# A change to a kernel

A Trainium2 kernel in raw Bass. Each change is traced through the code before it is run; then its result is given, and at the end why.

## The inputs

From the reference program:

~~~python
kernel_name = 'mk_seq_preln_d1_jaxref_r8_30e4da'
_drawn_inputs = setup_inputs
def setup_inputs(seed: int=0):
    np.random.seed(seed)
    _w = jnp.asarray
    def _L0_attn_setup():
        import math
        import jax, jax.numpy as jnp
        import numpy as np
        N_EMBD = 128
        N_HEAD = 16
        HEAD_DIM = N_EMBD // N_HEAD
        key = jax.random.key(seed)
        k1, k2, k3, k4, k5 = jax.random.split(key, 5)
        B, T, C = (1, 512, N_EMBD)
        s = 1.0 / math.sqrt(C)
        return {'x': jax.random.normal(k1, (B, T, C), dtype=jnp.float32), 'w_qkv': jax.random.normal(k2, (C, 3 * C), dtype=jnp.float32) * s, 'b_qkv': jnp.zeros((3 * C,), dtype=jnp.float32), 'w_proj': jax.random.normal(k3, (C, C), dtype=jnp.float32) * s, 'b_proj': jnp.zeros((C,), dtype=jnp.float32)}
    _L0_attn_in = _L0_attn_setup()
    def _L0_ffn_setup():
        import jax, jax.numpy as jnp
        import numpy as np
        B, S, D, H, E = (4, 256, 128, 512, 8)
        THRESHOLD = 0.5
        key = jax.random.key(seed)
        ks = jax.random.split(key, 7)
        s_in = 1.0 / np.sqrt(D)
        s_h = 1.0 / np.sqrt(H)
        return {'x': jax.random.normal(ks[0], (B, S, D), dtype=jnp.float32), 'Wg': jax.random.uniform(ks[1], (D, E), jnp.float32, -s_in, s_in), 'bg': jax.random.uniform(ks[2], (E,), jnp.float32, -s_in, s_in), 'W1': jax.random.uniform(ks[3], (E, D, H), jnp.float32, -s_in, s_in), 'b1': jax.random.uniform(ks[4], (E, H), jnp.float32, -s_in, s_in), 'W2': jax.random.uniform(ks[5], (E, H, D), jnp.float32, -s_h, s_h), 'b2': jax.random.uniform(ks[6], (E, D), jnp.float32, -s_h, s_h)}
    _L0_ffn_in = _L0_ffn_setup()
    _d = {'L0_attn_x': _L0_attn_in['x'], 'L0_attn_w_qkv': _L0_attn_in['w_qkv'], 'L0_attn_b_qkv': _L0_attn_in['b_qkv'], 'L0_attn_w_proj': _L0_attn_in['w_proj'], 'L0_attn_b_proj': _L0_attn_in['b_proj'], 'L0_ffn_Wg': _L0_ffn_in['Wg'], 'L0_ffn_bg': _L0_ffn_in['bg'], 'L0_ffn_W1': _L0_ffn_in['W1'], 'L0_ffn_b1': _L0_ffn_in['b1'], 'L0_ffn_W2': _L0_ffn_in['W2'], 'L0_ffn_b2': _L0_ffn_in['b2']}
    _x0 = _d['L0_attn_x']
    _d['L0_attn_x'] = jax.random.normal(jax.random.fold_in(jax.random.key(seed), 1), (8, 512, 128), dtype=_x0.dtype)
    del _x0
    return _d
def setup_inputs(seed=0):
    import zlib
    import numpy as np
    out = dict(_drawn_inputs(seed))
    spreads = {'L0_attn_b_qkv': (0.0, 0.1), 'L0_attn_b_proj': (0.0, 0.1)}
    factors = {}
    for name, (base, spread) in spreads.items():
        noise = np.random.default_rng([zlib.crc32(name.encode()), seed]).standard_normal(out[name].shape)
        drawn = base * np.exp(spread * noise) if base else spread * noise
        out[name] = jnp.asarray(drawn.astype(out[name].dtype))
    for name, factor in factors.items():
        out[name] = (out[name] * factor).astype(out[name].dtype)
    return out
~~~

## The kernel

This version passes the check below. Parts that the changes do not touch are left out, as marked.

~~~python
from contextlib import ExitStack
import numpy as np
import concourse.bass as bass
from concourse import mybir
F32 = mybir.dt.float32
F32R = mybir.dt.float32r
BF16 = mybir.dt.bfloat16
I32 = mybir.dt.int32
ALU = mybir.AluOpType
ACT = mybir.ActivationFunctionType
AX = mybir.AxisListType
BATCH, T, C = 8, 512, 128
HEADS, HD = 16, 8
EXPERTS, HIDDEN = 8, 512
P = 128
TB = T // P
HC = HIDDEN // P
SLOTS = EXPERTS * HC
PAIRS = HEADS // 2
GROUPS, GH = 4, 4
EPS = 1e-5
SCALE = float(HD) ** -0.5
MASKED = -1e38
RSQRT_SEED = 0x5F3759DF
NEWTON = 4
Q_PART = (0, 0, 1, 0, 1, 2)
K_PART = (0, 1, 0, 2, 1, 0)
M_SLOT = 6
STACK_DMAS = 7
MAX_UNITS = ([(3, (j,)) for j in range(GH)] + [(2, (j,)) for j in range(GH)]
             + [(qb, heads) for qb in (1, 0) for heads in ((0, 2), (1, 3))])
EXP_UNITS = []
# ... lines 33 to 36 left out
NMAX, NEXP = len(MAX_UNITS), len(EXP_UNITS)
PT_COL = {piece: u * T + sum((TB - q[1]) * P for q in unit[:n])
          for u, unit in enumerate(EXP_UNITS) for n, piece in enumerate(unit)}
def order_of_work():
    smax = [[("smax", g, u) for u in range(NMAX)] for g in range(GROUPS)]
    sexp = [[("sexp", g, u) for u in range(NEXP)] for g in range(GROUPS)]
    experts = [("z", 0)]
    for s in range(1, SLOTS):
        experts += [("z", s), ("y", s - 1)]
    experts += [("y", SLOTS - 1)]
    experts = iter(experts)
    def mix(main, n):
        out = []
        for k, step in enumerate(main):
            out += [step] + [next(experts) for _ in range((k + 1) * n // len(main)
                                                          - k * n // len(main))]
        return out
    def zipped(a, b):
        out = []
        for n in range(max(len(a), len(b))):
            out += a[n:n + 1] + b[n:n + 1]
        return out
    work = [("xbp",), ("xload",)] + smax[0][:4] + [("gate",)]
    work += mix(smax[0][4:], 6)
    work += mix(smax[1][:4] + [("nm", 0)] + smax[1][4:], 10)
    work += mix(zipped(smax[2][:4] + [("nm", 1)] + smax[2][4:], sexp[0]), 10)
    phase = zipped(smax[3][:4] + [("nm", 2)] + smax[3][4:], sexp[1])
    work += mix(phase[:8] + [("pv", 0)] + phase[8:], 11)
    work += mix([("oT", 0)] + sexp[2][:3] + [("nm", 3), ("pv", 1)] + sexp[2][3:], 6)
    work += [("ln1",)] + mix([("oT", 1)] + sexp[3][:3] + [("pv", 2)] + sexp[3][3:], 6)
    work += mix([("oT", 2), ("xT",), ("pv", 3), ("q",), ("k",), ("oT", 3), ("OT",), ("v",)], 6)
    work += [("stack",), ("proj",), ("ln2",)]
    work += list(experts) + [("x2T",), ("yT",), ("keep",)]
    return work
ORDER = order_of_work()
EXPERT_KINDS = ("gate", "z", "y", "yT")
NEXT_KINDS = ("xload", "ln1", "xT", "q", "k", "v", "stack")
FIRST_PREP = [("ln1",), ("xT",), ("q",), ("k",), ("v",), ("stack",)]
FIRST = [w for w in ORDER if w[0] not in EXPERT_KINDS]
LAST = [w for w in ORDER if w[0] not in NEXT_KINDS]
EXPERT_WORK = [w for w in ORDER if w[0] in EXPERT_KINDS]
V_KINDS = ("xT", "q", "k", "v", "smax", "nm", "oT", "OT", "proj", "x2T")
def turn(work):
    return {w: n for n, w in enumerate(w for w in work if w[0] in V_KINDS)}
CHAIN_NORM = 2 * TB + 4 + 3 * NEWTON
CHAIN_PREP = CHAIN_NORM + 3
CHAIN = CHAIN_PREP + CHAIN_NORM + 1 + 3 * GROUPS + GROUPS
NV_PREP, NV = len(turn(FIRST_PREP)), len(turn(ORDER))
NY = EXPERTS + 1
NBR = SLOTS + EXPERTS
def block_program(nc, x, w_qkv, b_qkv, w_proj, b_proj, w_gate, b_gate, w1, b1, w2, b2, out):
    gates_dram = nc.dram_tensor("gates", [EXPERTS, T], F32).ap()
    with ExitStack() as ctx:
        def sb(name, shape, dt=F32):
            return ctx.enter_context(nc.sbuf_tensor(name, shape, dt))
        def bank(name):
            return ctx.enter_context(nc.psum_tensor(name, [P, T], F32))
        def sem(name):
            return ctx.enter_context(nc.semaphore(name))
        ident = sb("ident", [P, P])
        ident16 = sb("ident16", [P, P], BF16)
        mask16 = sb("mask16", [P, P], BF16)
        zeros16 = sb("zeros16", [P, T], BF16)
# ... lines 100 to 111 left out
        w1_hi = sb("w1_hi", [P, EXPERTS * HIDDEN], F32R)
        w1_lo = sb("w1_lo", [P, EXPERTS * HIDDEN], F32R)
        w2_sb = sb("w2_sb", [P, SLOTS, C])
        b_rows = sb("b_rows", [NBR, P])
        b_cols = sb("b_cols", [P, NBR])
        b1_sb, b2_sb = b_cols[:, 0:SLOTS], b_cols[:, SLOTS:NBR]
        x_in = sb("x_in", [P, TB, C])
        x_bp = sb("x_bp", [P, TB, C])
        xn = sb("xn", [P, TB, C])
# ... lines 121 to 128 left out
        xT = sb("xT", [P, T])
        xT_hi = sb("xT_hi", [P, T], F32R)
        xT_lo = sb("xT_lo", [P, T], F32R)
        parts = sb("parts", [P, 6, T], BF16)
        rest = sb("rest", [P, 2, T])
        stack = sb("stack", [P, PAIRS, 2, T], BF16)
# ... lines 135 to 138 left out
        nmT = sb("nmT", [12, GROUPS, T], BF16)
        pt = sb("pt", [P, 2, NEXP * T])
        o_grp = sb("o_grp", [P, GROUPS, T])
        rden = sb("rden", [P, GROUPS, TB, GH])
        o_tok = sb("o_tok", [P, TB, C])
        oT = sb("oT", [P, T])
        x1 = sb("x1", [P, TB, C])
        x2n = sb("x2n", [P, TB, C])
        x2T = sb("x2T", [P, T])
        x2T_hi = sb("x2T_hi", [P, T], F32R)
        x2T_lo = sb("x2T_lo", [P, T], F32R)
# ... lines 150 to 153 left out
        wb = sb("wb", [P, EXPERTS, T])
        w1_in = wb
        hid = sb("hid", [P, 2, T])
        term = sb("term", [P, 2, T])
        acc = sb("acc", [P, T])
# ... lines 159 to 161 left out
        pv_bank = bank("pv_bank")
        z_bank = [bank("z_bank0"), bank("z_bank1")]
        y_bank = bank("y_bank")
        s_wqkv = sem("s_wqkv")
        s_wgt = sem("s_wgt")
        s_w1 = sem("s_w1")
        s_w2 = sem("s_w2")
        s_brow = sem("s_brow")
        s_bT = sem("s_bT")
        s_const = sem("s_const")
        s_vset = sem("s_vset")
        s_w1hi = sem("s_w1hi")
        s_w1lo = sem("s_w1lo")
        s_x = sem("s_x")
        s_xbp = sem("s_xbp")
        s_dve = sem("s_dve")
# ... lines 178 to 180 left out
        s_part = sem("s_part")
        s_stack = sem("s_stack")
        s_vfull = sem("s_vfull")
        s_vfree = sem("s_vfree")
        s_nm = sem("s_nm")
        s_mrow = [sem(f"s_mrow{g}") for g in range(GROUPS)]
# ... lines 187 to 190 left out
        s_og = sem("s_og")
        s_x2n = sem("s_x2n")
        s_x2T = sem("s_x2T")
# ... lines 194 to 197 left out
        s_gw = sem("s_gw")
        s_gout = sem("s_gout")
        s_wb = [sem("s_wb0"), sem("s_wb1")]
        s_z = sem("s_z")
        s_h = sem("s_h")
        s_y = sem("s_y")
        s_yfree = sem("s_yfree")
        s_acc = sem("s_acc")
        s_yT = sem("s_yT")
        s_out = sem("s_out")
        s_apart = {}
        primed = (s_h, s_y, s_yfree, s_gw, s_gout, s_acc, s_yT, s_out)
        def wait(eng, s, n):
            if not isinstance(n, int) or n > 0:
                eng.wait_ge(s, n + 1 if s in primed else n)
        def wait_apart(eng, s, n):
            if not isinstance(n, int) or n > 0:
                wait(eng, s, n)
                if not isinstance(n, int):
                    eng.sem_inc(s_apart[id(eng)], 1)
# ... lines 218 to 220 left out
        def steps_over_sequences(eng, step):
            step(-1, FIRST_PREP)
            step(0, FIRST)
            with eng.Fori(1, BATCH - 1) as i:
                step(i, ORDER)
            step(BATCH - 1, LAST)
            step(BATCH, EXPERT_WORK)
        def v_count(i):
            return 0 if isinstance(i, int) and i < 0 else NV_PREP + i * NV
        @block.sync
        def _(sp):
# ... lines 232 to 248 left out
            sp.dma_start(b_rows[0:SLOTS, :],
                         b1.rearrange("e (c p) -> (e c) p", p=P)).then_inc(s_brow, 16)
            sp.dma_start(b_rows[SLOTS:NBR, :], b2).then_inc(s_brow, 16)
            sp.dma_start(w1_in[:], w1.rearrange("e d h -> d e h")).then_inc(s_w1, 16)
            sp.dma_start(w2_sb[:], w2.rearrange("e (c p) d -> p (e c) d", p=P)).then_inc(s_w2, 16)
            def step(i, work):
                f, nxt, unit, first = i - 1, i + 1, turn(work), v_count(i)
                for w in work:
                    if w[0] == "gate":
                        wait_apart(sp, s_gw, f + 1)
                        sp.dma_start(gates_dram, g_w[:]).then_inc(s_gout, 16)
                        wait_apart(sp, s_gout, f * 16 + 16)
                        sp.wait_ge(s_w1lo, 1)
                        wait_apart(sp, s_yfree, f * NY)
                        for half, (e0, e1) in enumerate(((0, 2), (2, EXPERTS))):
                            sp.dma_start(wb[:, e0:e1],
                                         gates_dram[e0:e1].rearrange("(a e) t -> a e t", a=1)
                                         .broadcast_to([P, e1 - e0, T])).then_inc(s_wb[half], 16)
                    elif w[0] == "stack":
                        wait_apart(sp, s_part, nxt * 2 + 2)
                        wait_apart(sp, s_efull, nxt * GROUPS * NEXP)
                        if isinstance(i, int) and i < 0:
                            sp.wait_ge(s_const, 11)
                        for s, (a, b) in enumerate(zip(Q_PART, K_PART)):
                            src = parts[:, a:4 + b:3 + b - a, :]
                            sp.dma_start(stack[s::8, :, :, :], src).then_inc(s_stack, 16)
                        sp.dma_start(stack[M_SLOT::8, :, 0, :], zeros16[:]).then_inc(s_stack, 16)
                    elif w[0] == "nm":
                        g = w[1]
                        wait_apart(sp, s_vfree, first + unit[w] + 1)
                        for par in range(2):
                            r = 64 * par + M_SLOT
                            sp.dma_start(stack[r:r + 17:8, 2 * g:2 * g + 2, 0, :],
                                         nmT[6 * par:6 * par + 6, g, :]).then_inc(s_mrow[g], 16)
                    elif w[0] == "xload":
                        wait_apart(sp, s_xn, i * TB + TB)
                        wait_apart(sp, s_xbp, i + 1)
                        src = x_v[nxt] if isinstance(nxt, int) else \
                            x_v[bass.ds(nxt, 1)].rearrange("a p t c -> (a p) t c")
                        sp.dma_start(x_in[:], src).then_inc(s_x, 16)
                    elif w[0] == "yT":
                        wait_apart(sp, s_yfree, f * NY + NY)
                        dst = out_v[f] if isinstance(f, int) else \
                            out_v[bass.ds(f, 1)].rearrange("a p t c -> (a p) t c")
                        sp.dma_start(dst, o_sb[:]).then_inc(s_out, 16)
# ... lines 294 to 296 left out
        def _(pool):
            s_apart[id(pool)] = sem("s_apart_pool")
            g = nc.gpsimd
            g.memset(ident[:], 0.0).then_inc(s_const, 1)
            g.memset(ident16[:], 0.0).then_inc(s_const, 1)
            g.memset(mask16[:], 0.0).then_inc(s_const, 1)
            g.memset(zeros16[:], 0.0).then_inc(s_const, 1)
            g.memset(stack[:, :, 0, :], 0.0).then_inc(s_const, 1)
            g.memset(stack[:, :, 1, :], 1.0).then_inc(s_const, 1)
            g.memset(v_sb[:], 0.0).then_inc(s_const, 1)
            pool.wait_ge(s_const, 7)
            g.memset(v_sb[:, :, :, HD:HD + 1], 1.0).then_inc(s_const, 1)
            for m in (ident, ident16):
                g.affine_select(out=m[:], in_=m[:], compare_op=ALU.not_equal, fill=1.0, base=0,
                                pattern=[[-1, P]], channel_multiplier=1).then_inc(s_const, 1)
            g.affine_select(out=mask16[:], in_=mask16[:], compare_op=ALU.is_ge, fill=MASKED,
                            base=0, pattern=[[-1, P]], channel_multiplier=1).then_inc(s_const, 1)
            pool.wait_ge(s_w1hi, 1)
            g.tensor_tensor(w1_lo[:], w1_in[:].rearrange("p e h -> p (e h)"),
                            w1_hi[:].bitcast(F32), ALU.subtract).then_inc(s_w1lo, 1)
            def step(i, work):
                f = i - 1
                for w in work:
                    if w[0] == "xbp":
                        wait(pool, s_x, i * 16 + 16)
                        if isinstance(i, int) and i == 0:
                            pool.wait_ge(s_wqkv, 6 * 16)
                        wait(pool, s_vfree, v_count(i))
                        g.tensor_tensor(x_bp[:], x_in[:],
                                        bp[:].rearrange("p (a c) -> p a c", a=1)
                                        .broadcast_to([P, TB, C]), ALU.add).then_inc(s_xbp, 1)
                    elif w[0] == "sexp":
                        _, grp, u = w
                        n = grp * NEXP + u
                        wait_apart(pool, s_exp, i * GROUPS * NEXP + n + 1)
                        cols = [PT_COL[piece] for piece in EXP_UNITS[u]]
                        step_ = cols[1] - cols[0] if len(cols) > 1 else P
                        a = pt[:, grp % 2, cols[0]:cols[0] + step_ * (len(cols) - 1) + P]
                        if len(cols) > 1:
                            a = pt[:, grp % 2, u * T:(u + 1) * T]
                            if step_ == 2 * P:
                                a = a.rearrange("p (a c) -> p a c", a=2)[:, :, 0:P]
                            else:
                                a = a.rearrange("p (a c) -> p a c", a=4)[:, 0::3, :]
                        else:
                            a = a.rearrange("p (a c) -> p a c", a=1)
                        g.affine_select(out=a, in_=a, compare_op=ALU.is_ge, fill=0.0, base=0,
                                        pattern=[[0, len(cols)], [1, P]],
                                        channel_multiplier=-1).then_inc(s_mask, 1)
                    elif w[0] == "y" and w[1] % HC == HC - 1 and w[1] >= HC:
                        e = w[1] // HC
                        wait(pool, s_yfree, f * NY + 1 + e)
                        n = f * (EXPERTS - 1) + e - 1
                        if e > 1:
                            wait(pool, s_acc, n)
                        else:
                            wait(pool, s_yT, f)
                        g.tensor_tensor(acc[:], term[:, 0, :] if e == 1 else acc[:],
                                        term[:, e % 2, :], ALU.add).then_inc(s_acc, 1)
            steps_over_sequences(pool, step)
        @block.scalar
        def _(act):
            sc = nc.scalar
            act.wait_ge(s_w1, 16)
            sc.activation(w1_hi[:], w1_in[:].rearrange("p e h -> p (e h)"),
                          ACT.Copy).then_inc(s_w1hi, 1)
            def step(i, work):
                f, nxt, unit, first = i - 1, i + 1, turn(work), v_count(i)
                for w in work:
                    kind = w[0]
                    if kind == "gate":
                        wait(act, s_gate, f + 1)
                        wait(act, s_gw, f)
                        sc.activation(g_tanh[:], y_bank[0:EXPERTS, :], ACT.Tanh, scale=0.5,
                                      bias=hbg[:]).then_inc(s_gtanh, 1)
                    elif kind in ("q", "k"):
                        qk = int(kind == "k")
                        wait(act, s_vfull, first + unit[w] + 1)
                        wait(act, s_stack, nxt * 16 * STACK_DMAS)
                        sc.activation(parts[:, 3 * qk, :], v_bank[unit[w] % 2][:], ACT.Identity,
                                      bias=bqk[:, qk:qk + 1]).then_inc(s_part0, 1)
                    elif kind == "z":
                        s = w[1]
                        wait(act, s_z, f * SLOTS + s + 1)
                        wait(act, s_y, f * SLOTS + max(s - 1, 0))
                        sc.activation(hid[:, s % 2, :], z_bank[s % 2][:], ACT.Relu,
                                      bias=b1_sb[:, s:s + 1]).then_inc(s_h, 1)
                    elif kind == "sexp":
                        _, grp, u = w
                        n = grp * NEXP + u
                        wait(act, s_efull, i * GROUPS * NEXP + n + 1)
                        if u == 0:
                            wait(act, s_pv, i * GROUPS + grp - 1 if grp else i * GROUPS)
                        sc.activation(pt[:, grp % 2, u * T:(u + 1) * T], e_bank[n % 2][:],
                                      ACT.Exp, scale=SCALE).then_inc(s_exp, 1)
                    elif kind == "pv":
                        grp = w[1]
                        wait(act, s_pv, i * GROUPS + grp + 1)
                        sc.activation(o_grp[:, grp, :], pv_bank[:], ACT.Copy).then_inc(s_og, 1)
                    elif kind == "keep":
                        wait(act, s_vfree, first + unit[("proj",)] + 1)
                        wait(act, s_yfree, i * NY)
                        sc.activation(x1_old[:], x1[:], ACT.Copy).then_inc(s_x1old, 1)
            steps_over_sequences(act, step)
        @block.vector
        def _(dve):
# ... lines 403 to 413 left out
                def chained(ins):
                    ins.then_inc(s_dve, 1)
                    chain[0] += 1
                def settle(how=wait):
                    how(dve, s_dve, base[0] + chain[0])
# ... lines 419 to 458 left out
            def step(i, work):
# ... lines 460 to 462 left out
                for w in work:
# ... lines 464 to 489 left out
                    elif kind in ("q", "k"):
                        qk = int(kind == "k")
                        wait(dve, s_part0, nxt * 2 + qk + 1)
                        v.scalar_tensor_tensor(out=rest[:, qk, :], in0=b[:],
                                               scalar=bqk[:, qk:qk + 1], in1=parts[:, 3 * qk, :],
                                               op0=ALU.add, op1=ALU.subtract).then_inc(s_vfree, 1)
                        wait(dve, s_vfree, unit + 1)
                        wait(dve, s_stack, nxt * 16 * STACK_DMAS)
                        v.tensor_copy(parts[:, 3 * qk + 1, :], rest[:, qk, :]).then_inc(s_dve, 1)
                        chain[0] += 1
                        wait(dve, s_dve, base[0] + chain[0])
                        v.tensor_tensor(parts[:, 3 * qk + 2, :], rest[:, qk, :],
                                        parts[:, 3 * qk + 1, :], ALU.subtract).then_inc(s_part, 1)
                    elif kind == "v":
                        wait(dve, s_pv, nxt * GROUPS)
                        if isinstance(i, int) and i < 0:
                            dve.wait_ge(s_const, 8)
# ... lines 507 to 538 left out
                    elif kind == "nm":
                        grp = w[1]
                        wait(dve, s_mrow[grp], i * 32)
                        v.tensor_copy(nmT[:, grp, :], b[:].bitcast(BF16)[0:12, 0:T])\
                            .then_inc(s_vfree, 1)
                    elif kind == "oT":
                        grp = w[1]
# ... lines 546 to 565 left out
                    elif kind == "x2T":
                        wait(dve, s_z, i * SLOTS)
                        v.tensor_copy(x2T[:], b[:]).then_inc(s_vfree, 1)
                        wait(dve, s_vfree, unit + 1)
                        v.tensor_copy(x2T_hi[:], x2T[:]).then_inc(s_dve, 1)
                        chain[0] += 1
                        wait(dve, s_dve, base[0] + chain[0])
                        v.tensor_tensor(x2T_lo[:], x2T[:], x2T_hi[:].bitcast(F32),
                                        ALU.subtract).then_inc(s_x2T, 1)
                    elif kind == "y" and w[1] % HC == HC - 1:
                        e = w[1] // HC
                        wait(dve, s_y, f * SLOTS + w[1] + 1)
                        if e in (0, 2):
                            wait(dve, s_wb[e // 2], f * 16 + 16)
                        wait(dve, s_acc, f * (EXPERTS - 1) + (max(e - 2, 1) if e > 1 else 0))
                        v.scalar_tensor_tensor(out=term[:, e % 2, :], in0=y_bank[:],
                                               scalar=b2_sb[:, e:e + 1], in1=wb[:, e, :],
                                               op0=ALU.add, op1=ALU.mult).then_inc(s_yfree, 1)
                    elif kind == "yT":
                        wait(dve, s_yT, f + 1)
# ... lines 586 to 595 left out
        def _(pe):
            mm = nc.tensor.matmul
            def split_matmul(dst, hi, lo, x_hi, x_lo):
                mm(dst, hi, x_lo, start=True, stop=False)
                mm(dst, lo, x_hi, start=False, stop=False)
                return mm(dst, hi, x_hi, start=False, stop=True)
            def four_transposes(dst, src, identity):
                for t in range(TB):
                    last = nc.tensor.transpose(dst[:, t * P:(t + 1) * P], src(t), identity)
                return last
            pe.wait_ge(s_const, 11)
            pe.wait_ge(s_brow, 32)
            nc.tensor.transpose(y_bank[:, 0:NBR], b_rows[:], ident[0:NBR, 0:NBR]).then_inc(s_bT, 1)
            pe.wait_ge(s_vset, 10)
            def step(i, work):
                f, nxt, units, first = i - 1, i + 1, turn(work), v_count(i)
                for w in work:
# ... lines 613 to 617 left out
                    if kind == "gate":
                        wait(pe, s_x2T, f + 1)
                        wait(pe, s_yfree, f * NY)
                        split_matmul(y_bank[:], wg_hi[:], wg_lo[:], x2T_hi[:],
                                     x2T_lo[:]).then_inc(s_gate, 1)
# ... lines 623 to 685 left out
                    elif kind == "oT":
                        grp = w[1]
                        wait(pe, s_og, i * GROUPS + grp + 1)
                        four_transposes(b, lambda t: o_grp[:, grp, t * P:(t + 1) * P],
# ... lines 690 to 702 left out
                    elif kind == "z":
                        s = w[1]
                        if s == 0:
                            if not isinstance(i, int) or i == 1:
                                pe.wait_ge(s_w1lo, 1)
                        wait(pe, s_h, f * SLOTS + max(s - 1, 0))
# ... lines 709 to 711 left out
                    elif kind == "y":
                        s = w[1]
                        wait(pe, s_h, f * SLOTS + s + 1)
# ... lines 715 to 718 left out
                        mm(y_bank[:], w2_sb[:, s, :], hid[:, s % 2, :], start=(s % HC == 0),
                           stop=(s % HC == HC - 1)).then_inc(s_y, 1)
                    elif kind == "yT":
                        wait(pe, s_acc, f * (EXPERTS - 1) + EXPERTS - 1)
                        wait(pe, s_yfree, f * NY + EXPERTS)
                        four_transposes(y_bank, lambda t: acc[:, t * P:(t + 1) * P],
                                        ident[:]).then_inc(s_yT, 1)
            pe.wait_ge(s_w2, 16)
            steps_over_sequences(pe, step)
_INS = ["L0_attn_x", "L0_attn_w_qkv", "L0_attn_b_qkv", "L0_attn_w_proj", "L0_attn_b_proj",
        "L0_ffn_Wg", "L0_ffn_bg", "L0_ffn_W1", "L0_ffn_b1", "L0_ffn_W2", "L0_ffn_b2"]
def kernel(**inputs):
# ... lines 731 to 734 left out
    for name in _INS:
        a = np.ascontiguousarray(inputs[name])
        arrays[f"in_{name}"] = a
        args.append(nc.dram_tensor(f"in_{name}", a.shape, mybir.dt.from_np(a.dtype),
                                   kind="ExternalInput").ap())
    out = nc.dram_tensor("out_x", (BATCH, T, C), F32, kind="ExternalOutput").ap()
# ... lines 741 to 744 left out
~~~

## The check

Each version is built for the chip and then run in the instruction-level simulator with its race detector on. The run must end, and the outputs must be finite and agree with the reference within bounds. A version can fail by a data race, a semaphore race, a deadlock, NaN or inf, wrong values, a read of memory that it has not written, or a refusal by the build. The simulator fills memory that was never written with NaN and refuses most reads of bytes that still belong to an earlier tile.

## Change 1, to the kernel above

~~~diff
--- before.py
+++ after.py
@@ -37,19 +37,25 @@
 NMAX, NEXP = len(MAX_UNITS), len(EXP_UNITS)
 PT_COL = {piece: u * T + sum((TB - q[1]) * P for q in unit[:n])
           for u, unit in enumerate(EXP_UNITS) for n, piece in enumerate(unit)}
+def low_products(s):
+    last = s % HC == HC - 1
+    return [("ylo", s)] + ([("term", s // HC)] if last else [])
 def order_of_work():
     smax = [[("smax", g, u) for u in range(NMAX)] for g in range(GROUPS)]
     sexp = [[("sexp", g, u) for u in range(NEXP)] for g in range(GROUPS)]
-    experts = [("z", 0)]
-    for s in range(1, SLOTS):
-        experts += [("z", s), ("y", s - 1)]
-    experts += [("y", SLOTS - 1)]
+    experts = [[("z", 0)]]
+    for s in range(SLOTS):
+        if s:
+            experts += [low_products(s - 1)]
+        experts += [[("z", s + 1), ("lo", s)]] if s + 1 < SLOTS else [[("lo", s)]]
+        experts += [[("yhi", s)]]
     experts = iter(experts)
     def mix(main, n):
         out = []
         for k, step in enumerate(main):
-            out += [step] + [next(experts) for _ in range((k + 1) * n // len(main)
-                                                          - k * n // len(main))]
+            out += [step]
+            for _ in range((k + 1) * n // len(main) - k * n // len(main)):
+                out += next(experts)
         return out
     def zipped(a, b):
         out = []
@@ -57,19 +63,22 @@
             out += a[n:n + 1] + b[n:n + 1]
         return out
     work = [("xbp",), ("xload",)] + smax[0][:4] + [("gate",)]
-    work += mix(smax[0][4:], 6)
-    work += mix(smax[1][:4] + [("nm", 0)] + smax[1][4:], 10)
-    work += mix(zipped(smax[2][:4] + [("nm", 1)] + smax[2][4:], sexp[0]), 10)
+    work += mix(smax[0][4:], 9)
+    work += mix(smax[1][:4] + [("nm", 0)] + smax[1][4:], 15)
+    work += mix(zipped(smax[2][:4] + [("nm", 1)] + smax[2][4:], sexp[0]), 14)
     phase = zipped(smax[3][:4] + [("nm", 2)] + smax[3][4:], sexp[1])
-    work += mix(phase[:8] + [("pv", 0)] + phase[8:], 11)
-    work += mix([("oT", 0)] + sexp[2][:3] + [("nm", 3), ("pv", 1)] + sexp[2][3:], 6)
-    work += [("ln1",)] + mix([("oT", 1)] + sexp[3][:3] + [("pv", 2)] + sexp[3][3:], 6)
-    work += mix([("oT", 2), ("xT",), ("pv", 3), ("q",), ("k",), ("oT", 3), ("OT",), ("v",)], 6)
+    work += mix(phase[:8] + [("pv", 0)] + phase[8:], 15)
+    work += mix([("oT", 0)] + sexp[2][:3] + [("nm", 3), ("pv", 1)] + sexp[2][3:], 9)
+    work += [("ln1",)] + mix([("oT", 1)] + sexp[3][:3] + [("pv", 2)] + sexp[3][3:], 9)
+    work += mix([("oT", 2), ("xT",), ("pv", 3), ("q",), ("k",), ("oT", 3), ("OT",), ("v",)], 13)
     work += [("stack",), ("proj",), ("ln2",)]
-    work += list(experts) + [("x2T",), ("yT",), ("keep",)]
+    for item in experts:
+        work += item
+    ylo, term = low_products(SLOTS - 1)
+    work += [ylo, ("x2T",), term, ("yT",), ("keep",)]
     return work
 ORDER = order_of_work()
-EXPERT_KINDS = ("gate", "z", "y", "yT")
+EXPERT_KINDS = ("gate", "z", "lo", "yhi", "ylo", "term", "yT")
 NEXT_KINDS = ("xload", "ln1", "xT", "q", "k", "v", "stack")
 FIRST_PREP = [("ln1",), ("xT",), ("q",), ("k",), ("v",), ("stack",)]
 FIRST = [w for w in ORDER if w[0] not in EXPERT_KINDS]
@@ -83,6 +92,7 @@
 CHAIN = CHAIN_PREP + CHAIN_NORM + 1 + 3 * GROUPS + GROUPS
 NV_PREP, NV = len(turn(FIRST_PREP)), len(turn(ORDER))
 NY = EXPERTS + 1
+WB = EXPERTS // 2
 NBR = SLOTS + EXPERTS
 def block_program(nc, x, w_qkv, b_qkv, w_proj, b_proj, w_gate, b_gate, w1, b1, w2, b2, out):
     gates_dram = nc.dram_tensor("gates", [EXPERTS, T], F32).ap()
@@ -96,7 +106,6 @@
         ident = sb("ident", [P, P])
         ident16 = sb("ident16", [P, P], BF16)
         mask16 = sb("mask16", [P, P], BF16)
-        zeros16 = sb("zeros16", [P, T], BF16)
         wqkv_in = sb("wqkv_in", [P, 3 * C])
         wqk_hi = sb("wqk_hi", [P, 2, C], F32R)
         wqk_lo = sb("wqk_lo", [P, 2, C], F32R)
@@ -111,7 +120,8 @@
         hbg = sb("hbg", [EXPERTS, 1])
         w1_hi = sb("w1_hi", [P, EXPERTS * HIDDEN], F32R)
         w1_lo = sb("w1_lo", [P, EXPERTS * HIDDEN], F32R)
-        w2_sb = sb("w2_sb", [P, SLOTS, C])
+        w2_hi = sb("w2_hi", [P, SLOTS * C], F32R)
+        w2_lo = sb("w2_lo", [P, SLOTS * C], F32R)
         b_rows = sb("b_rows", [NBR, P])
         b_cols = sb("b_cols", [P, NBR])
         b1_sb, b2_sb = b_cols[:, 0:SLOTS], b_cols[:, SLOTS:NBR]
@@ -130,30 +140,31 @@
         xT_hi = sb("xT_hi", [P, T], F32R)
         xT_lo = sb("xT_lo", [P, T], F32R)
         parts = sb("parts", [P, 6, T], BF16)
-        rest = sb("rest", [P, 2, T])
+        rest = sb("rest", [P, T])
         stack = sb("stack", [P, PAIRS, 2, T], BF16)
         v_sb = sb("v_sb", [P, TB, HEADS, 32])
         rowmax = sb("rowmax", [P, GROUPS, TB, 2, 2])
         nm16 = sb("nm16", [P, GROUPS, TB, 2, 3, 2], BF16)
         nmr = sb("nmr", [P, GROUPS, TB, 2, 2])
-        nmT = sb("nmT", [12, GROUPS, T], BF16)
+        nmT = sb("nmT", [12, 2, T], BF16)
         pt = sb("pt", [P, 2, NEXP * T])
-        o_grp = sb("o_grp", [P, GROUPS, T])
+        w1_in, w2_in = pt[:, 0, 0:EXPERTS * HIDDEN], pt[:, 1, 0:SLOTS * C]
+        o_grp = sb("o_grp", [P, 2, T])
         rden = sb("rden", [P, GROUPS, TB, GH])
         o_tok = sb("o_tok", [P, TB, C])
         oT = sb("oT", [P, T])
         x1 = sb("x1", [P, TB, C])
-        x2n = sb("x2n", [P, TB, C])
-        x2T = sb("x2T", [P, T])
+        x2n = xn
         x2T_hi = sb("x2T_hi", [P, T], F32R)
         x2T_lo = sb("x2T_lo", [P, T], F32R)
         x1_old = sb("x1_old", [P, TB, C])
         g_tanh = sb("g_tanh", [EXPERTS, T])
         g_prob = sb("g_prob", [EXPERTS, T])
         g_w = sb("g_w", [EXPERTS, T])
-        wb = sb("wb", [P, EXPERTS, T])
-        w1_in = wb
-        hid = sb("hid", [P, 2, T])
+        wb = sb("wb", [P, WB, T])
+        h_hi = sb("h_hi", [P, 2, T], F32R)
+        h_all = sb("h_all", [P, T])
+        h_lo = sb("h_lo", [P, 2, T], F32R)
         term = sb("term", [P, 2, T])
         acc = sb("acc", [P, T])
         o_sb = sb("o_sb", [P, TB, C])
@@ -170,8 +181,8 @@
         s_bT = sem("s_bT")
         s_const = sem("s_const")
         s_vset = sem("s_vset")
-        s_w1hi = sem("s_w1hi")
-        s_w1lo = sem("s_w1lo")
+        s_whi = sem("s_whi")
+        s_wlo = sem("s_wlo")
         s_x = sem("s_x")
         s_xbp = sem("s_xbp")
         s_dve = sem("s_dve")
@@ -190,23 +201,25 @@
         s_pv = sem("s_pv")
         s_og = sem("s_og")
         s_x2n = sem("s_x2n")
-        s_x2T = sem("s_x2T")
         s_x1old = sem("s_x1old")
         s_gate = sem("s_gate")
         s_gtanh = sem("s_gtanh")
         s_gprob = sem("s_gprob")
         s_gw = sem("s_gw")
         s_gout = sem("s_gout")
-        s_wb = [sem("s_wb0"), sem("s_wb1")]
+        s_wb = sem("s_wb")
         s_z = sem("s_z")
-        s_h = sem("s_h")
-        s_y = sem("s_y")
+        s_hhi = sem("s_hhi")
+        s_hall = sem("s_hall")
+        s_hlo = sem("s_hlo")
+        s_yhi = sem("s_yhi")
+        s_ylo = sem("s_ylo")
         s_yfree = sem("s_yfree")
         s_acc = sem("s_acc")
         s_yT = sem("s_yT")
         s_out = sem("s_out")
         s_apart = {}
-        primed = (s_h, s_y, s_yfree, s_gw, s_gout, s_acc, s_yT, s_out)
+        primed = (s_hhi, s_hall, s_hlo, s_yhi, s_ylo, s_yfree, s_gw, s_gout, s_acc, s_yT, s_out)
         def wait(eng, s, n):
             if not isinstance(n, int) or n > 0:
                 eng.wait_ge(s, n + 1 if s in primed else n)
@@ -249,8 +262,10 @@
             sp.dma_start(b_rows[0:SLOTS, :],
                          b1.rearrange("e (c p) -> (e c) p", p=P)).then_inc(s_brow, 16)
             sp.dma_start(b_rows[SLOTS:NBR, :], b2).then_inc(s_brow, 16)
-            sp.dma_start(w1_in[:], w1.rearrange("e d h -> d e h")).then_inc(s_w1, 16)
-            sp.dma_start(w2_sb[:], w2.rearrange("e (c p) d -> p (e c) d", p=P)).then_inc(s_w2, 16)
+            sp.dma_start(w1_in.rearrange("p (e h) -> p e h", e=EXPERTS),
+                         w1.rearrange("e d h -> d e h")).then_inc(s_w1, 16)
+            sp.dma_start(w2_in.rearrange("p (s d) -> p s d", s=SLOTS),
+                         w2.rearrange("e (c p) d -> p (e c) d", p=P)).then_inc(s_w2, 16)
             def step(i, work):
                 f, nxt, unit, first = i - 1, i + 1, turn(work), v_count(i)
                 for w in work:
@@ -258,28 +273,30 @@
                         wait_apart(sp, s_gw, f + 1)
                         sp.dma_start(gates_dram, g_w[:]).then_inc(s_gout, 16)
                         wait_apart(sp, s_gout, f * 16 + 16)
-                        sp.wait_ge(s_w1lo, 1)
                         wait_apart(sp, s_yfree, f * NY)
-                        for half, (e0, e1) in enumerate(((0, 2), (2, EXPERTS))):
-                            sp.dma_start(wb[:, e0:e1],
-                                         gates_dram[e0:e1].rearrange("(a e) t -> a e t", a=1)
-                                         .broadcast_to([P, e1 - e0, T])).then_inc(s_wb[half], 16)
+                        sp.dma_start(wb[:], gates_dram[0:WB].rearrange("(a e) t -> a e t", a=1)
+                                     .broadcast_to([P, WB, T])).then_inc(s_wb, 16)
+                    elif w == ("term", WB - 1):
+                        wait_apart(sp, s_yfree, f * NY + WB)
+                        sp.dma_start(wb[:], gates_dram[WB:].rearrange("(a e) t -> a e t", a=1)
+                                     .broadcast_to([P, WB, T])).then_inc(s_wb, 16)
                     elif w[0] == "stack":
                         wait_apart(sp, s_part, nxt * 2 + 2)
                         wait_apart(sp, s_efull, nxt * GROUPS * NEXP)
                         if isinstance(i, int) and i < 0:
-                            sp.wait_ge(s_const, 11)
+                            sp.wait_ge(s_const, 10)
                         for s, (a, b) in enumerate(zip(Q_PART, K_PART)):
                             src = parts[:, a:4 + b:3 + b - a, :]
                             sp.dma_start(stack[s::8, :, :, :], src).then_inc(s_stack, 16)
-                        sp.dma_start(stack[M_SLOT::8, :, 0, :], zeros16[:]).then_inc(s_stack, 16)
+                        sp.dma_start(stack[M_SLOT::8, :, 0, :],
+                                     stack[M_SLOT + 1::8, :, 0, :]).then_inc(s_stack, 16)
                     elif w[0] == "nm":
                         g = w[1]
                         wait_apart(sp, s_vfree, first + unit[w] + 1)
                         for par in range(2):
                             r = 64 * par + M_SLOT
                             sp.dma_start(stack[r:r + 17:8, 2 * g:2 * g + 2, 0, :],
-                                         nmT[6 * par:6 * par + 6, g, :]).then_inc(s_mrow[g], 16)
+                                         nmT[6 * par:6 * par + 6, g % 2, :]).then_inc(s_mrow[g], 16)
                     elif w[0] == "xload":
                         wait_apart(sp, s_xn, i * TB + TB)
                         wait_apart(sp, s_xbp, i + 1)
@@ -300,20 +317,22 @@
             g.memset(ident[:], 0.0).then_inc(s_const, 1)
             g.memset(ident16[:], 0.0).then_inc(s_const, 1)
             g.memset(mask16[:], 0.0).then_inc(s_const, 1)
-            g.memset(zeros16[:], 0.0).then_inc(s_const, 1)
             g.memset(stack[:, :, 0, :], 0.0).then_inc(s_const, 1)
             g.memset(stack[:, :, 1, :], 1.0).then_inc(s_const, 1)
             g.memset(v_sb[:], 0.0).then_inc(s_const, 1)
-            pool.wait_ge(s_const, 7)
+            pool.wait_ge(s_const, 6)
             g.memset(v_sb[:, :, :, HD:HD + 1], 1.0).then_inc(s_const, 1)
             for m in (ident, ident16):
                 g.affine_select(out=m[:], in_=m[:], compare_op=ALU.not_equal, fill=1.0, base=0,
                                 pattern=[[-1, P]], channel_multiplier=1).then_inc(s_const, 1)
             g.affine_select(out=mask16[:], in_=mask16[:], compare_op=ALU.is_ge, fill=MASKED,
                             base=0, pattern=[[-1, P]], channel_multiplier=1).then_inc(s_const, 1)
-            pool.wait_ge(s_w1hi, 1)
-            g.tensor_tensor(w1_lo[:], w1_in[:].rearrange("p e h -> p (e h)"),
-                            w1_hi[:].bitcast(F32), ALU.subtract).then_inc(s_w1lo, 1)
+            pool.wait_ge(s_whi, 1)
+            g.tensor_tensor(w1_lo[:], w1_in, w1_hi[:].bitcast(F32),
+                            ALU.subtract).then_inc(s_wlo, 1)
+            pool.wait_ge(s_whi, 2)
+            g.tensor_tensor(w2_lo[:], w2_in, w2_hi[:].bitcast(F32),
+                            ALU.subtract).then_inc(s_wlo, 1)
             def step(i, work):
                 f = i - 1
                 for w in work:
@@ -343,12 +362,11 @@
                         g.affine_select(out=a, in_=a, compare_op=ALU.is_ge, fill=0.0, base=0,
                                         pattern=[[0, len(cols)], [1, P]],
                                         channel_multiplier=-1).then_inc(s_mask, 1)
-                    elif w[0] == "y" and w[1] % HC == HC - 1 and w[1] >= HC:
-                        e = w[1] // HC
+                    elif w[0] == "term" and 1 <= w[1] < EXPERTS - 1:
+                        e = w[1]
                         wait(pool, s_yfree, f * NY + 1 + e)
-                        n = f * (EXPERTS - 1) + e - 1
                         if e > 1:
-                            wait(pool, s_acc, n)
+                            wait(pool, s_acc, f * (EXPERTS - 2) + e - 1)
                         else:
                             wait(pool, s_yT, f)
                         g.tensor_tensor(acc[:], term[:, 0, :] if e == 1 else acc[:],
@@ -358,8 +376,9 @@
         def _(act):
             sc = nc.scalar
             act.wait_ge(s_w1, 16)
-            sc.activation(w1_hi[:], w1_in[:].rearrange("p e h -> p (e h)"),
-                          ACT.Copy).then_inc(s_w1hi, 1)
+            sc.activation(w1_hi[:], w1_in, ACT.Copy).then_inc(s_whi, 1)
+            act.wait_ge(s_w2, 16)
+            sc.activation(w2_hi[:], w2_in, ACT.Copy).then_inc(s_whi, 1)
             def step(i, work):
                 f, nxt, unit, first = i - 1, i + 1, turn(work), v_count(i)
                 for w in work:
@@ -378,21 +397,28 @@
                     elif kind == "z":
                         s = w[1]
                         wait(act, s_z, f * SLOTS + s + 1)
-                        wait(act, s_y, f * SLOTS + max(s - 1, 0))
-                        sc.activation(hid[:, s % 2, :], z_bank[s % 2][:], ACT.Relu,
-                                      bias=b1_sb[:, s:s + 1]).then_inc(s_h, 1)
+                        wait(act, s_yhi, f * SLOTS + max(s - 1, 0))
+                        sc.activation(h_hi[:, s % 2, :], z_bank[s % 2][:], ACT.Relu,
+                                      bias=b1_sb[:, s:s + 1]).then_inc(s_hhi, 1)
+                        wait(act, s_hlo, f * SLOTS + s)
+                        sc.activation(h_all[:], z_bank[s % 2][:], ACT.Relu,
+                                      bias=b1_sb[:, s:s + 1]).then_inc(s_hall, 1)
                     elif kind == "sexp":
                         _, grp, u = w
                         n = grp * NEXP + u
                         wait(act, s_efull, i * GROUPS * NEXP + n + 1)
                         if u == 0:
                             wait(act, s_pv, i * GROUPS + grp - 1 if grp else i * GROUPS)
+                            if isinstance(i, int) and i == 0 and grp < 2:
+                                act.wait_ge(s_wlo, 2)
                         sc.activation(pt[:, grp % 2, u * T:(u + 1) * T], e_bank[n % 2][:],
                                       ACT.Exp, scale=SCALE).then_inc(s_exp, 1)
                     elif kind == "pv":
                         grp = w[1]
                         wait(act, s_pv, i * GROUPS + grp + 1)
-                        sc.activation(o_grp[:, grp, :], pv_bank[:], ACT.Copy).then_inc(s_og, 1)
+                        if grp > 1:
+                            wait(act, s_vfull, first + unit[("oT", grp - 2)] + 1)
+                        sc.activation(o_grp[:, grp % 2, :], pv_bank[:], ACT.Copy).then_inc(s_og, 1)
                     elif kind == "keep":
                         wait(act, s_vfree, first + unit[("proj",)] + 1)
                         wait(act, s_yfree, i * NY)
@@ -490,20 +516,21 @@
                     elif kind in ("q", "k"):
                         qk = int(kind == "k")
                         wait(dve, s_part0, nxt * 2 + qk + 1)
-                        v.scalar_tensor_tensor(out=rest[:, qk, :], in0=b[:],
+                        wait(dve, s_part, nxt * 2 + qk)
+                        v.scalar_tensor_tensor(out=rest[:], in0=b[:],
                                                scalar=bqk[:, qk:qk + 1], in1=parts[:, 3 * qk, :],
                                                op0=ALU.add, op1=ALU.subtract).then_inc(s_vfree, 1)
                         wait(dve, s_vfree, unit + 1)
                         wait(dve, s_stack, nxt * 16 * STACK_DMAS)
-                        v.tensor_copy(parts[:, 3 * qk + 1, :], rest[:, qk, :]).then_inc(s_dve, 1)
+                        v.tensor_copy(parts[:, 3 * qk + 1, :], rest[:]).then_inc(s_dve, 1)
                         chain[0] += 1
                         wait(dve, s_dve, base[0] + chain[0])
-                        v.tensor_tensor(parts[:, 3 * qk + 2, :], rest[:, qk, :],
+                        v.tensor_tensor(parts[:, 3 * qk + 2, :], rest[:],
                                         parts[:, 3 * qk + 1, :], ALU.subtract).then_inc(s_part, 1)
                     elif kind == "v":
                         wait(dve, s_pv, nxt * GROUPS)
                         if isinstance(i, int) and i < 0:
-                            dve.wait_ge(s_const, 8)
+                            dve.wait_ge(s_const, 7)
                         v.tensor_tensor(v_sb[:, :, :, 0:HD],
                                         b[:].rearrange("p (t h d) -> p t h d", t=TB, d=HD),
                                         bv[:].rearrange("p (a h d) -> p a h d", a=1, d=HD)
@@ -538,8 +565,8 @@
                             v.tensor_tensor(part[2], r, part[1], ALU.subtract).then_inc(s_nm, 1)
                     elif kind == "nm":
                         grp = w[1]
-                        wait(dve, s_mrow[grp], i * 32)
-                        v.tensor_copy(nmT[:, grp, :], b[:].bitcast(BF16)[0:12, 0:T])\
+                        wait(dve, s_mrow[(grp + 2) % GROUPS], i * 32 + (32 if grp > 1 else 0))
+                        v.tensor_copy(nmT[:, grp % 2, :], b[:].bitcast(BF16)[0:12, 0:T])\
                             .then_inc(s_vfree, 1)
                     elif kind == "oT":
                         grp = w[1]
@@ -565,21 +592,28 @@
                         layernorm(x1, x2n, s_x2n)
                     elif kind == "x2T":
                         wait(dve, s_z, i * SLOTS)
-                        v.tensor_copy(x2T[:], b[:]).then_inc(s_vfree, 1)
-                        wait(dve, s_vfree, unit + 1)
-                        v.tensor_copy(x2T_hi[:], x2T[:]).then_inc(s_dve, 1)
+                        v.tensor_copy(x2T_hi[:], b[:]).then_inc(s_dve, 1)
                         chain[0] += 1
                         wait(dve, s_dve, base[0] + chain[0])
-                        v.tensor_tensor(x2T_lo[:], x2T[:], x2T_hi[:].bitcast(F32),
-                                        ALU.subtract).then_inc(s_x2T, 1)
-                    elif kind == "y" and w[1] % HC == HC - 1:
-                        e = w[1] // HC
-                        wait(dve, s_y, f * SLOTS + w[1] + 1)
-                        if e in (0, 2):
-                            wait(dve, s_wb[e // 2], f * 16 + 16)
-                        wait(dve, s_acc, f * (EXPERTS - 1) + (max(e - 2, 1) if e > 1 else 0))
+                        v.tensor_tensor(x2T_lo[:], b[:], x2T_hi[:].bitcast(F32),
+                                        ALU.subtract).then_inc(s_vfree, 1)
+                    elif kind == "lo":
+                        s = w[1]
+                        wait(dve, s_hall, f * SLOTS + s + 1)
+                        wait(dve, s_ylo, f * SLOTS + max(s - 1, 0))
+                        v.tensor_tensor(h_lo[:, s % 2, :], h_all[:], h_hi[:, s % 2, :].bitcast(F32),
+                                        ALU.subtract).then_inc(s_hlo, 1)
+                    elif kind == "term":
+                        e = w[1]
+                        wait(dve, s_ylo, f * SLOTS + (e + 1) * HC)
+                        if e % WB == 0:
+                            wait(dve, s_wb, f * 32 + 16 * (e // WB + 1))
+                        if e == 1:
+                            wait(dve, s_yT, f)
+                        else:
+                            wait(dve, s_acc, f * (EXPERTS - 2) + (max(e - 2, 1) if e else 0))
                         v.scalar_tensor_tensor(out=term[:, e % 2, :], in0=y_bank[:],
-                                               scalar=b2_sb[:, e:e + 1], in1=wb[:, e, :],
+                                               scalar=b2_sb[:, e:e + 1], in1=wb[:, e % WB, :],
                                                op0=ALU.add, op1=ALU.mult).then_inc(s_yfree, 1)
                     elif kind == "yT":
                         wait(dve, s_yT, f + 1)
@@ -603,7 +637,7 @@
                 for t in range(TB):
                     last = nc.tensor.transpose(dst[:, t * P:(t + 1) * P], src(t), identity)
                 return last
-            pe.wait_ge(s_const, 11)
+            pe.wait_ge(s_const, 10)
             pe.wait_ge(s_brow, 32)
             nc.tensor.transpose(y_bank[:, 0:NBR], b_rows[:], ident[0:NBR, 0:NBR]).then_inc(s_bT, 1)
             pe.wait_ge(s_vset, 10)
@@ -616,7 +650,7 @@
                         b = v_bank[units[w] % 2]
                         wait(pe, s_vfree, first + max(units[w] - 1, 0))
                     if kind == "gate":
-                        wait(pe, s_x2T, f + 1)
+                        wait(pe, s_vfree, first)
                         wait(pe, s_yfree, f * NY)
                         split_matmul(y_bank[:], wg_hi[:], wg_lo[:], x2T_hi[:],
                                      x2T_lo[:]).then_inc(s_gate, 1)
@@ -686,7 +720,7 @@
                     elif kind == "oT":
                         grp = w[1]
                         wait(pe, s_og, i * GROUPS + grp + 1)
-                        four_transposes(b, lambda t: o_grp[:, grp, t * P:(t + 1) * P],
+                        four_transposes(b, lambda t: o_grp[:, grp % 2, t * P:(t + 1) * P],
                                         ident[:]).then_inc(s_vfull, 1)
                     elif kind == "OT":
                         wait(pe, s_vfree, unit)
@@ -703,27 +737,36 @@
                     elif kind == "z":
                         s = w[1]
                         if s == 0:
-                            if not isinstance(i, int) or i == 1:
-                                pe.wait_ge(s_w1lo, 1)
-                        wait(pe, s_h, f * SLOTS + max(s - 1, 0))
+                            pe.wait_ge(s_wlo, 2)
+                        wait(pe, s_hall, f * SLOTS + max(s - 1, 0))
                         split_matmul(z_bank[s % 2][:], w1_hi[:, s * P:(s + 1) * P],
                                      w1_lo[:, s * P:(s + 1) * P], x2T_hi[:],
                                      x2T_lo[:]).then_inc(s_z, 1)
-                    elif kind == "y":
+                    elif kind == "yhi":
                         s = w[1]
-                        wait(pe, s_h, f * SLOTS + s + 1)
+                        wait(pe, s_hhi, f * SLOTS + s + 1)
                         if s == 0:
                             wait(pe, s_gtanh, f + 1)
                         elif s % HC == 0:
                             wait(pe, s_yfree, f * NY + s // HC)
-                        mm(y_bank[:], w2_sb[:, s, :], hid[:, s % 2, :], start=(s % HC == 0),
-                           stop=(s % HC == HC - 1)).then_inc(s_y, 1)
+                        mm(y_bank[:], w2_lo[:, s * C:(s + 1) * C], h_hi[:, s % 2, :],
+                           start=(s % HC == 0), stop=False)
+                        mm(y_bank[:], w2_hi[:, s * C:(s + 1) * C], h_hi[:, s % 2, :],
+                           start=False, stop=False).then_inc(s_yhi, 1)
+                    elif kind == "ylo":
+                        s = w[1]
+                        wait(pe, s_hlo, f * SLOTS + s + 1)
+                        mm(y_bank[:], w2_hi[:, s * C:(s + 1) * C], h_lo[:, s % 2, :],
+                           start=False, stop=(s % HC == HC - 1)).then_inc(s_ylo, 1)
                     elif kind == "yT":
-                        wait(pe, s_acc, f * (EXPERTS - 1) + EXPERTS - 1)
+                        wait(pe, s_acc, (f + 1) * (EXPERTS - 2))
                         wait(pe, s_yfree, f * NY + EXPERTS)
-                        four_transposes(y_bank, lambda t: acc[:, t * P:(t + 1) * P],
-                                        ident[:]).then_inc(s_yT, 1)
-            pe.wait_ge(s_w2, 16)
+                        for t in range(TB):
+                            cols = slice(t * P, (t + 1) * P)
+                            mm(y_bank[:, cols], acc[:, cols], ident[:], start=True, stop=False)
+                            last = mm(y_bank[:, cols], term[:, (EXPERTS - 1) % 2, cols], ident[:],
+                                      start=False, stop=True)
+                        last.then_inc(s_yT, 1)
             steps_over_sequences(pe, step)
 _INS = ["L0_attn_x", "L0_attn_w_qkv", "L0_attn_b_qkv", "L0_attn_w_proj", "L0_attn_b_proj",
         "L0_ffn_Wg", "L0_ffn_bg", "L0_ffn_W1", "L0_ffn_b1", "L0_ffn_W2", "L0_ffn_b2"]
~~~

### Trace

1. The hunks, in order.
- `order_of_work`: expert items become `z`, `lo`, `yhi`, `ylo`, `term`; the mix counts and the tail change; `EXPERT_KINDS` follows.
- Tiles: `zeros16` and `x2T` go. `w2_sb` becomes `w2_hi`/`w2_lo`. `rest` is halved. `nmT` and `o_grp` get two slots, `wb` gets four experts. `w1_in`/`w2_in` alias `pt`, `x2n` aliases `xn`, and `hid` becomes `h_hi`, `h_all`, `h_lo`.
- Semaphores: `s_whi`, `s_wlo`, one `s_wb`, `s_hhi`, `s_hall`, `s_hlo`, `s_yhi`, `s_ylo`; `s_x2T` goes; `primed` is updated.
- sync: weight loads into `pt`, `wb` in two trips, the row-6 clearing source, `nmT` slots.
- gpsimd: `s_const` total, `w2_lo`, `acc` for e = 1..6.
- scalar: weight high parts, two Relu per `z`, guards on `pt` and `o_grp`.
- vector: `rest`, `nmT`, `x2T`, `lo`, `term`.
- tensor: gate wait, `s_wlo`, `yhi`/`ylo`, and `yT` by matmul.

2. Item count. The list holds 1 + 2·32 + 31 = 96 items. The mixes take 9+15+14+15+9+9+13 = 84, leaving 12, so `next(experts)` never runs dry. `low_products(31)` returns exactly two entries, `("ylo", 31)` and `("term", 7)`, for the tail. This closes.

3. Space. Per partition in KiB: -1 (`zeros16`), +16 (`w2`), -2, -2, -4, -2, -2, -8, +6 gives +1. Some tiles are in left-out lines, so the total cannot be formed; growth is 1024 bytes.

4. Weights in `pt`. `w1_in` needs 4096 columns of `pt[:, 0]`. A group has 4·(4+3+2+1)·128 = 5120 exponent columns, so NEXP·512 is at least 5120 if the units cover them. Could `sexp` overwrite the raw weights too early? Its first writes of each half are at i = 0, grp 0 and 1, behind `act.wait_ge(s_wlo, 2)`. `s_wlo` reaches 2 only after both subtractions, which wait on both `s_whi` copies. PE waits `s_wlo` 2 at `z` 0, so removing the `s_w2` wait loses nothing. Closed.

5. `s_const`. Memsets give 6, the ones column 7, the three selects 10. The printed waits become 6, 7 and 10, all reachable. Row 7 of `stack` plane 0 is the new zero source: the stacking DMAs write rows 0 to 5 modulo 8, the clearing writes 6, and `nm` writes 6, 14, 22 plus 64·par. Row 7 therefore keeps its memset zero, and the first use waits for 10. Closed.

6. Hidden chunks. For s = 2, `h_hi[0]` was read by `yhi` 0 and `lo` 0. ACT waits `s_yhi` 1, and its own `z` 1 already waited `s_hlo` 1. `h_all` is rewritten only after `s_hlo` f·32+s. PE `z` 2 waits `s_hall` 1, after both Relu reads of bank 0. ScalarE's queue is strict FIFO by the Trainium skill's PSUM page, so the later Relu's `s_hall` follows the first Relu. `h_lo[0]` for s = 2 waits `s_ylo` 1. At s = 0 each of these waits covers the whole previous sequence; at s = 31 the counts are 30 (`s_yhi`), 31 (`s_hlo`) and 30 (`s_ylo`). Is there a cycle between ACT `z(s)` and DVE `lo(s-1)`? `lo(s-1)` needs `s_hall` s, given by `z(s-1)`, and an older `ylo`. No cycle.

7. `y_bank`. For s = 0..3 the order on PE is `yhi`, `ylo`, and `start=True` appears only at s % 4 = 0. `yhi` 4 waits `s_yfree` f·9+1, after term 0. `z` goes to other banks. In `yT`, each 128-column group is finished before the next `start=True`; by the PSUM page `first_mm` clears bits and not data, so finished columns stay. Closed.

8. Terms. `s_acc` now rises 6 per sequence. Term 2 waits f·6+1, term 3 f·6+1, term 7 f·6+5; term 0 waits f·6 and term 1 waits `s_yT` f, after PE's read of `term[1]`. `yT` waits (f+1)·6 and `s_yfree` f·9+8. For `wb`, the second load waits f·9+4, after terms 0..3; term 4 waits f·32+32. The next write of `gates_dram` follows `s_gw`, behind a gate that waited for all terms. Closed.

9. Shared tiles. `nm` 2 waits `s_mrow[0]` at i·32+32, `nm` 0 waits `s_mrow[2]` at i·32. `pv` 2 waits for the `oT` 0 transposes; `pv` 0 of the next sequence follows older PE transposes through `s_pv`. `rest` waits on the preceding `s_part`. For `xn`, `ln2` follows `proj`, which follows `xT` on PE, and the next `ln1` follows DVE's `x2T`. The inside of `layernorm` is left out. The printed order shows no overlap.

10. The gate wait. `s_x2T` at f+1 is replaced by `wait(pe, s_vfree, first)`, with `first = v_count(i)` = NV_PREP + i·NV. `x2T` is the last V kind of a step and now increments `s_vfree` on its second instruction. At i = 1, step -1 gave NV_PREP and step 0 ran `FIRST`, which drops only expert kinds, none of them in `V_KINDS`: NV increments. The wait is met exactly by `x2T`. Trips i = 2..7 follow steps that run `ORDER`, also NV each, so they are met.

11. Does i = 8 have the same sum? Step 7 runs `LAST = [w for w in ORDER if w[0] not in NEXT_KINDS]`. `NEXT_KINDS` contains `xT`, `q`, `k` and `v`, and all four are in `V_KINDS`. Each appears once in `ORDER`, so step 7 gives only NV - 4 increments. Then `step(BATCH, EXPERT_WORK)` starts with the gate at i = 8 and waits for NV_PREP + 8·NV. The total ever given is NV_PREP + 7·NV + NV - 4, four short.

12. Could anything else supply four? `EXPERT_WORK` has no V kind, and its printed vector branches increment `s_hlo` and `s_yfree`, not `s_vfree`. The per-step count must be exactly one per V unit, since consumers wait on `first + unit[w] + 1` and Pool's `xbp` waits on `v_count(i)`. `s_vfree` is not in `primed`, so no offset enters. Before the change no instruction of step 8 used `v_count(8)`: `xbp` is not in `EXPERT_WORK`, and the V-unit waits do not occur there. The new gate line is its first use.

13. Consequence. PE stops at the gate of the last sequence. `s_gate` never reaches 8, so ACT waits at tanh, `g_w` is not made, SP waits on `s_gw`, and every later expert item waits on PE. The last sequence's output is never stored. This holds on every schedule. No earlier fault was found in the printed lines, so the forecast is a hang in the final expert step.

Verdict before the run: it deadlocks (chance of passing: 3 in 100).

### Result

The version deadlocked.

~~~text
DeadlockException: Deadlock detected!
simulate(): machine quiescent with 6 timeline(s) still parked — deadlock:
  The program has branches, so an instruction said to be still to come may never run.
  Core 0: PE is stuck at I-5626 (EventSemaphore, just before kernel.py:633): s_vfree (Sem119) is 504 and must be >= 508. Everything found on this core that adds to it has run; DVE I-3196 (TensorTensor, kernel.py:598) is the last in program order.
  Core 0: DVE is stuck at I-3205 (TensorScalarPtr, kernel.py:498): s_gtanh (Sem133) is 7 and must be >= 8. ACT I-1562 (Activation, kernel.py:389) would add 1, but comes 1 instruction after I-1561, where ACT is stuck.
  Core 0: PL is stuck at I-716 (EventSemaphore, just before kernel.py:372): s_yfree (Sem144) is 64 and must be >= 66. DVE I-3224 (TensorScalarPtr, kernel.py:615) would add 1, but comes 12 instructions after I-3205, where DVE is stuck; 8 more instructions would add to it.
  Core 0: SP is stuck at I-230 (DMACopy, kernel.py:274): s_gw (Sem135) is 8 and must be >= 9. DVE I-3208 (TensorScalarPtr, kernel.py:502) would add 1, but comes 2 instructions after I-3205, where DVE is stuck.
  Core 0: ACT is stuck at I-1561 (EventSemaphore, just before kernel.py:389): s_gate (Sem132) is 7 and must be >= 8. PE I-5629 (Matmult, kernel.py:635) would add 1, but comes 3 instructions after I-5626, where PE is stuck.
~~~

## Trying a fix

Step 11 found this. PE's wait for 508 is `NV_PREP + 8 * NV` with 4 and 63; `s_vfree` rests at 504, with every increment found on the core already run. Correcting `v_count(BATCH)` keeps the new gate wait and its ordering behind the last `x2T`.

~~~diff
--- before.py
+++ after.py
@@ -240,4 +240,6 @@
             step(BATCH, EXPERT_WORK)
         def v_count(i):
+            if isinstance(i, int) and i == BATCH:
+                return i * NV
             return 0 if isinstance(i, int) and i < 0 else NV_PREP + i * NV
         @block.sync
~~~

The last gate now waits for 8·63 = 504, which the final `x2T` supplies, so both halves of the last input are still ordered before the matmuls. Earlier counts keep their values. The failed run never reached the last expert sequence or the comparison, so wrong values or a fault there could still show; the printed counts for `s_acc`, `s_yfree` and `s_wb` close, which makes a pass likely. Chance of passing: 83 in 100.

The patched version passed the check.

The run confirms that the hang was the only obstacle to passing, though it was not run on a chip. The patch cures the fault: the gate still waits for the last `x2T`, with no added order, and no part of the change is given up. `return i * NV` holds because the four V units prepared in step -1 equal the four that `LAST` drops. No other printed line needs mending.

## Why change 1 failed

A wait on a running count may ask only for increments that the program gives without first needing that wait to pass; here, at the last gate, those are the increments of the steps before it. `v_count(i)` is `NV_PREP + i * NV`, which assumes that step -1 gave `NV_PREP` and that each later step ran all of `ORDER`'s V units; `LAST` is shorter.

In the kernel before the change, the gate counted `s_x2T`, one per sequence, and nothing printed for `EXPERT_WORK` waited on `v_count(8)`.

A chip would hang too, since no instruction raises `s_vfree` further; the Trainium skill's page on debugging hangs lists unsatisfiable semaphore waits as a cause. This was not run on a chip.

The trace in hindsight. Steps 11 and 12 decided it, and step 13's chain through `s_gate`, tanh and `s_gw` matches the parked engines.

Step 9 rested partly on `layernorm`, whose body is left out, and step 3 formed only the growth of 1 KiB. The patched version differs from the failing one only in `v_count`. Its pass therefore settles, for this check, the doubts about space, the `pt` and `xn` aliases, the two-slot tiles and the `y_bank` groups. The trace named no second fault, and the run showed none.

To carry over. When a wait is put on a shared running count, compute that count for the first and last steps from the work lists those steps really run. A formula that assumes the full list can ask for increments that a shortened last step never gives.
